# A change to a kernel

A Trainium2 kernel in raw Bass for eight cores. Each change is traced through the code before it is run; then its result is given, and at the end why.

## The inputs

From the reference program:

~~~python
kernel_name = 'mk_sandwich_d1_jaxref_1024_ff3187'
def setup_inputs(seed: int = 0):
    np.random.seed(seed)
    _w = jnp.asarray
    def _L0_attn_setup():
        import jax, jax.numpy as jnp
        import numpy as np
        B, S, H, HS, BLK = (4, 4096, 16, 1024, 64)
        D = HS // H
        key = jax.random.key(seed)
        ks = jax.random.split(key, 7)
        s = np.float32(1.0 / np.sqrt(HS))
        return {'hidden_states': jax.random.normal(ks[0], (B, S, HS), jnp.float32), 'Wq': jax.random.normal(ks[1], (HS, HS), jnp.float32) * s, 'bq': jax.random.normal(ks[2], (HS,), jnp.float32) * s, 'Wk': jax.random.normal(ks[3], (HS, HS), jnp.float32) * s, 'bk': jax.random.normal(ks[4], (HS,), jnp.float32) * s, 'Wv': jax.random.normal(ks[5], (HS, HS), jnp.float32) * s, 'bv': jax.random.normal(ks[6], (HS,), jnp.float32) * s}
    _L0_attn_in = _L0_attn_setup()
    def _L0_ffn_setup():
        import jax, jax.numpy as jnp
        import numpy as np
        DIM = 1024
        HIDDEN = 3072
        SCALE = 1.0 / 127.0
        def _dequant(w_int, dtype):
            return w_int.astype(dtype) * jnp.asarray(SCALE, dtype)
        key = jax.random.key(seed)
        k_x, k_g, k_u, k_d = jax.random.split(key, 4)
        x = jax.random.normal(k_x, (4, 2048, DIM), dtype=jnp.float32)
        w_gate = jax.random.randint(k_g, (HIDDEN, DIM), -127, 128, dtype=jnp.int32)
        w_up = jax.random.randint(k_u, (HIDDEN, DIM), -127, 128, dtype=jnp.int32)
        w_down = jax.random.randint(k_d, (DIM, HIDDEN), -127, 128, dtype=jnp.int32)
        return {'x': x, 'w_gate': w_gate, 'w_up': w_up, 'w_down': w_down}
    _L0_ffn_in = _L0_ffn_setup()
    _d = {
        "L0_attn_hidden_states": _L0_attn_in["hidden_states"],
        "L0_attn_Wq": _L0_attn_in["Wq"],
        "L0_attn_bq": _L0_attn_in["bq"],
        "L0_attn_Wk": _L0_attn_in["Wk"],
        "L0_attn_bk": _L0_attn_in["bk"],
        "L0_attn_Wv": _L0_attn_in["Wv"],
        "L0_attn_bv": _L0_attn_in["bv"],
        "L0_ffn_w_gate": _L0_ffn_in["w_gate"],
        "L0_ffn_w_up": _L0_ffn_in["w_up"],
        "L0_ffn_w_down": _L0_ffn_in["w_down"],
    }
    _x0 = _d["L0_attn_hidden_states"]
    _d["L0_attn_hidden_states"] = jax.random.normal(jax.random.fold_in(jax.random.key(seed), 1), (8, 4096, 1024), dtype=_x0.dtype)
    del _x0
    return _d
~~~

## The kernel

This version passes the check below.

~~~python
import numpy as np
import concourse.bass as bass
import concourse.mybir as mybir
from concourse.bass_utils import run_bass_kernel_spmd
F32 = mybir.dt.float32
BF16 = mybir.dt.bfloat16
I32 = mybir.dt.int32
AF = mybir.ActivationFunctionType
ALU = mybir.AluOpType
S = 4096
DM = 1024
H = 16
FF = 3072
NT = S // 128
NCH = S // 512
NU = 8
NHC = FF // 128
QSCALE = 0.125
DQ = float(np.float32(1.0 / 127.0))
S2 = DQ * DQ
EPS = 1e-5
VW = H * 65
BAND = [(2, 0, 0, 1, 1, 4), (2, 1, 0, 3, 5, 3), (2, 1, 3, -1, 0, 1),
        (3, 0, 0, 2, 3, 4), (3, 1, 0, 4, 7, 1), (3, 1, 1, 0, 0, 3)]
BW = 21 * 64
PW = 2 * (512 + 512 + BW)
WHERE = {(0, -1): 576, (0, 0): 1088, (0, 1): 0, (1, 0): 1216, (1, 1): 128, (1, 2): 640,
         (2, 1): 256, (2, 2): 768, (2, 3): 320, (3, 2): 896, (3, 3): 448, (3, 4): 960}
WQKV, MID, KV, PQ, TOP = 0, 49152, 98304, 147456, 172032
class Eng:
    def __init__(self, e, sem):
        self.e, self.sem, self.n, self.seen = e, sem, 0, {}
    def sig(self, instr):
        instr.then_inc(self.sem, 1)
        self.n += 1
        return self.sem, self.n
    def need(self, *tokens):
        for t in tokens:
            if t is not None and self.seen.get(id(t[0]), 0) < t[1]:
                self.e.wait_ge(t[0], t[1])
                self.seen[id(t[0])] = t[1]
class Dma:
    def __init__(self, nc, name):
        self.sem, self.n = nc.alloc_semaphore(name), 0
    def sig(self, instr):
        instr.then_inc(self.sem, 16)
        self.n += 16
        return self.sem, self.n
def build_nc():
    nc = bass.Bass("TRN2", target_bir_lowering=False)
    def dram_in(name, shape, dtype):
        return nc.dram_tensor(name, shape, dtype, kind="ExternalInput").ap()
    x_in = dram_in("x_in", [S, DM], F32)
    wq_d = dram_in("wq", [NU, 128, 1024], F32)
    wk_d = dram_in("wk", [NU, 128, 1024], F32)
    wv_d = dram_in("wv", [2, 128, 4096], F32)
    bq_d = dram_in("bq", [128, NU], F32)
    bk_d = dram_in("bk", [128, NU], F32)
    bv_d = dram_in("bv", [1, DM], F32)
    wgT_d = dram_in("wgT", [NHC, 128, 1024], I32)
    wuT_d = dram_in("wuT", [NHC, 128, 1024], I32)
    wdT_d = dram_in("wdT", [NHC, 128, 1024], I32)
    out_d = nc.dram_tensor("out", [S, DM], F32, kind="ExternalOutput").ap()
    attn_d = nc.dram_tensor("attn_d", [S, DM], F32, kind="Internal").ap()
    x1_d = nc.dram_tensor("x1_d", [S, DM], F32, kind="Internal").ap()
    wgb_d = nc.dram_tensor("wgb_d", [NHC, 128, 1024], BF16, kind="Internal").ap()
    wub_d = nc.dram_tensor("wub_d", [NHC, 128, 1024], BF16, kind="Internal").ap()
    wdb_d = nc.dram_tensor("wdb_d", [NHC, 128, 1024], BF16, kind="Internal").ap()
    te, dv, ac, po, sy = nc.tensor, nc.vector, nc.scalar, nc.gpsimd, nc.sync
    TE = Eng(te, nc.alloc_semaphore("s_te"))
    DV = Eng(dv, nc.alloc_semaphore("s_dv"))
    AC = Eng(ac, nc.alloc_semaphore("s_ac"))
    PO = Eng(po, nc.alloc_semaphore("s_po"))
    SY = Eng(sy, None)
    base = (nc.sbuf_base + 31) // 32 * 32
    def at(name, off, cols, dtype):
        return nc.alloc_sbuf_tensor_at(name, [128, cols], dtype, offset=base + off)
    wk_sb = at("wk_sb", WQKV, 8192, BF16)
    wv_sb = at("wv_sb", WQKV + 16384, 8192, BF16)
    wq_sb = at("wq_sb", WQKV + 32768, 8192, BF16)
    xTs = [at("xT%d" % i, MID + o, 4096, BF16) for i, o in enumerate((0, 32768, 8192))]
    xst = at("xst", MID + 16384, 3 * DM, F32)
    xn = at("xn", MID + 28672, 2 * DM, BF16)
    bv_rep = at("bv_rep", MID + 40960, DM, F32)
    qg = at("qg", MID + 45056, 1024, BF16)
    kg = at("kg", MID + 47104, 1024, BF16)
    kt = at("kt", KV, 3 * 4096, BF16)
    v_sb = at("v_sb", KV + 24576, 11 * VW, BF16)
    pb = at("pb", PQ, 2 * PW, BF16)
    qb = at("qb", PQ + 4 * PW, 2 * 512, BF16)
    wst = at("wst", TOP, 4 * 1024, F32)
    gacc = at("gacc", TOP + 8192, VW, F32)
    ast = at("ast", TOP + 32768, 3 * 512, F32)
    wg_sb = at("wg_sb", WQKV, NHC * 1024, BF16)
    wu_sb = at("wu_sb", MID, NHC * 1024, BF16)
    wd_sb = at("wd_sb", KV, NHC * 1024, BF16)
    hsw = at("hsw", PQ, NHC * 512, BF16)
    x2T = at("x2T", TOP, 2 * 4096, BF16)
    xx = at("xx", TOP + 16384, 2 * DM, F32)
    attn = at("attn", TOP + 24576, DM, F32)
    xn2 = at("xn2", TOP + 28672, DM, BF16)
    sgb = at("sgb", TOP + 30720, 2 * 512, BF16)
    x1r = at("x1r", TOP + 34816, DM, F32)
    ident = at("ident_sb", TOP + 38912, 128, BF16)
    small = at("small", TOP + 39168, 160, F32)
    bqs, bk = small[:, 0:8], small[:, 8:16]
    mhalf = small[:, 16:17]
    rzs = [small[:, 17 + i * 8:25 + i * 8] for i in range(3)]
    def st_(k):
        return small[:, 49 + k * 12:61 + k * 12]
    def mv_(k):
        return small[:, 109 + k * 2:111 + k * 2]
    def sc_(k, i):
        return small[:, 119 + k * 4 + i:120 + k * 4 + i]
    ps = nc.alloc_psum_tensor("ps", [128, 8 * 512], F32)
    rot, pc, psS = ps[:, 0:1024], ps[:, 1024:2048], ps[:, 2048:4096]
    gp, upp, yp = ps[:, 0:1024], ps[:, 1024:2048], ps[:, 2048:4096]
    tok = {}
    def stats(k, src, scale):
        st, mv = st_(k), mv_(k)
        dv.bn_stats(st[:, 0:6], src[:, 0:512])
        DV.need(DV.sig(dv.bn_stats(st[:, 6:12], src[:, 512:1024])))
        DV.need(DV.sig(dv.bn_aggr(mv, st)))
        t = DV.sig(dv.tensor_scalar(sc_(k, 0), mv[:, 1:2], scale, EPS, ALU.mult, ALU.add))
        PO.need(t, tok["mhalf"])
        return PO.sig(po.tensor_tensor(sc_(k, 1), sc_(k, 0), mhalf, ALU.pow))
    def normalise(k, out, src):
        return DV.sig(dv.tensor_scalar(out, src, mv_(k)[:, 0:1], sc_(k, 1),
                                       ALU.subtract, ALU.mult))
    d_x = [Dma(nc, "d_x%d" % i) for i in range(6)]
    d_xt = [Dma(nc, "d_xt%d" % i) for i in range(4)]
    d_wq = [Dma(nc, "d_wq%d" % i) for i in range(4)]
    d_wv = [Dma(nc, "d_wv%d" % i) for i in range(2)]
    d_small, d_pc = Dma(nc, "d_small"), Dma(nc, "d_pc")
    d_bv = Dma(nc, "d_bv")
    d_as = [Dma(nc, "d_as%d" % i) for i in range(3)]
    def x_at(t):
        if t in (3, 4, 5):
            return (xx[:, 0:DM], xx[:, DM:2 * DM], attn[:])[t - 3]
        return xst[:, (t % 3) * DM:(t % 3 + 1) * DM]
    def x_load(t):
        SY.need(tok.get(("xn", t - 6 if t < 9 else t - 3)))
        tok["x", t] = d_x[t if t < 6 else t % 3].sig(sy.dma_start(
            x_at(t), x_in[t * 128:(t + 1) * 128, :]))
    d_ws = [Dma(nc, "d_ws%d" % i) for i in range(4)]
    def wst_at(u):
        return wst[:, u % 4 * 1024:(u % 4 + 1) * 1024]
    def wst_load(u):
        SY.need(tok.get(("wk", u - 4)))
        tok["wst", u] = d_ws[u % 4].sig(sy.dma_start(wst_at(u), wk_d[u]))
    for u in range(3):
        x_load(2 * u)
        x_load(2 * u + 1)
        wst_load(u)
    tok["mhalf"] = DV.sig(dv.memset(mhalf, -0.5))
    PO.need(PO.sig(po.memset(ident[:], 1.0)))
    tok["id"] = PO.sig(po.affine_select(ident[:], ident[:], [[-1, 128]], ALU.is_equal, 0.0,
                                        base=0, channel_multiplier=1))
    for i in range(2):
        zeros = pb[:, i * PW + 2048:(i + 1) * PW].rearrange("p (h e) -> p h e", h=2)
        po.memset(zeros[:, :, 0:1280].rearrange("p h (g e) -> p h g e", g=4)[:, :, :, 0:64], 0.0)
        po.memset(zeros[:, :, 1280:BW], 0.0)
    tok["ones"] = PO.sig(po.memset(v_sb[:, 64:11 * VW:65], 1.0))
    def w_load(name, d_w, w_sb, w_d, i):
        tok[name, 2 * i] = tok[name, 2 * i + 1] = d_w[i].sig(po.dma_start(
            w_sb[:, i * 2048:(i + 1) * 2048].rearrange("p (u e) -> p u e", u=2),
            w_d[2 * i:2 * i + 2].rearrange("u p e -> p u e")))
    def wk_cast(u):
        out = wk_sb[:, u * 1024:(u + 1) * 1024]
        if u < 3:
            AC.need(tok["wst", u])
            tok["wk", u] = AC.sig(ac.activation(out, wst_at(u), AF.Identity))
        else:
            DV.need(tok["wst", u])
            tok["wk", u] = DV.sig(dv.tensor_copy(out, wst_at(u)))
    def wq_load(i):
        w_load("wq", d_wq, wq_sb, wq_d, i)
    def wv_load(n):
        tok["wv", n] = d_wv[n].sig(po.dma_start(wv_sb[:, n * 4096:(n + 1) * 4096], wv_d[n]))
    d_small.sig(ac.dma_start(bqs, bq_d))
    t_small = d_small.sig(ac.dma_start(bk, bk_d))
    AC.need(tok["mhalf"])
    ac.activation(sc_(0, 3), mhalf, AF.Exp)
    def ln1_a(t):
        DV.need(tok["x", t], tok.get(("xn", t - 2)))
        tok["r0", t] = stats(3 + t % 2, x_at(t), 1.0)
    def ln1_b(t):
        DV.need(tok["r0", t], tok.get(("xTr", t - 2)))
        tok["xn", t] = normalise(3 + t % 2, xn[:, (t % 2) * DM:(t % 2 + 1) * DM], x_at(t))
        if 6 <= t < NT - 3:
            x_load(t + 3)
    def xT_tile(t):
        return xTs[t // 4 % 3].rearrange("p (d k) -> p d k", d=8)[
            :, :, t % 4 * 128:(t % 4 + 1) * 128]
    def xT_dma(t):
        SY.need(tok["xn", t], tok.get(("qmm", t // 4 - 3)))
        tok["xT", t] = tok["xTr", t] = d_xt[t % 4].sig(sy.dma_start_transpose(
            xT_tile(t), xn[:, (t % 2) * DM:(t % 2 + 1) * DM]))
    def xT_pe(t):
        bank = psS[:, (t % 4) * 512:(t % 4 + 1) * 512].bitcast(BF16)
        TE.need(tok["xn", t], tok["id"], tok.get(("xT", t - 4)))
        for d in range(8):
            mm = te.transpose(bank[:, d * 128:(d + 1) * 128],
                              xn[:, (t % 2) * DM + d * 128:(t % 2) * DM + (d + 1) * 128], ident[:])
        tok["xTr", t] = t_t = TE.sig(mm)
        AC.need(t_t)
        tok["xT", t] = AC.sig(ac.activation(
            xT_tile(t), bank.rearrange("p (d k) -> p d k", d=8), AF.Identity))
    rot_free, rot_n = [None, None], [0]
    def rot_bank():
        b = rot_n[0] % 2
        rot_n[0] += 1
        TE.need(rot_free[b])
        return b, rot[:, b * 512:(b + 1) * 512]
    def v_slot(t):
        return 10 if t == 0 else (t - 1) % 10
    def xT_sl(c, dc, lo, w):
        return xTs[c % 3][:, dc * 512 + lo:dc * 512 + lo + w]
    def q_buf(c, u):
        o = (c * NU + u) % 2 * 512
        return qb[:, o:o + 512]
    def qk_group(c, u, name, w_sb, between=None):
        b, bank = rot_bank()
        TE.need(tok[name, u], *(tok["xT", 4 * c + j] for j in range(4)))
        for dc in range(8):
            if dc == 4 and between is not None:
                between()
            mm = te.matmul(bank, w_sb[:, u * 1024 + dc * 128:u * 1024 + (dc + 1) * 128],
                           xT_sl(c, dc, 0, 512), start=(dc == 0), stop=(dc == 7))
        return b, bank, TE.sig(mm)
    def k_group(c, u):
        b, bank, t = qk_group(c, u, "wk", wk_sb)
        AC.need(t, t_small)
        o = (c % 3) * 4096 + u * 512
        if c == 0:
            ac.activation(kg[:, u * 128:(u + 1) * 128], bank[:, 0:128], AF.Identity,
                          bias=bk[:, u:u + 1], scale=1.0)
        rot_free[b] = tok["k", c, u] = AC.sig(ac.activation(
            kt[:, o:o + 512], bank, AF.Identity, bias=bk[:, u:u + 1], scale=1.0))
    def k_half(p, u):
        c, h = p // 2, p % 2
        b, bank = rot_bank()
        TE.need(tok["wk", u], tok["xT", 2 * p], tok["xT", 2 * p + 1])
        for dc in range(8):
            mm = te.matmul(bank[:, 0:256], wk_sb[:, u * 1024 + dc * 128:u * 1024 + (dc + 1) * 128],
                           xT_sl(c, dc, h * 256, 256), start=(dc == 0), stop=(dc == 7))
        AC.need(TE.sig(mm), t_small)
        if p == 0:
            ac.activation(kg[:, u * 128:(u + 1) * 128], bank[:, 0:128], AF.Identity,
                          bias=bk[:, u:u + 1], scale=1.0)
        o = c * 4096 + u * 512 + h * 256
        rot_free[b] = tok["k", c, u] = AC.sig(ac.activation(
            kt[:, o:o + 256], bank[:, 0:256], AF.Identity, bias=bk[:, u:u + 1], scale=1.0))
    def q_group(c, u, between=None):
        b, bank, t = qk_group(c, u, "wq", wq_sb, between)
        tok["qmm", c] = t
        DV.need(t, tok["bqs"])
        if c == 0:
            dv.tensor_scalar(qg[:, u * 128:(u + 1) * 128], bank[:, 0:128],
                             QSCALE, bqs[:, u:u + 1], ALU.mult, ALU.add)
        rot_free[b] = tok["q", c, u] = DV.sig(dv.tensor_scalar(
            q_buf(c, u), bank, QSCALE, bqs[:, u:u + 1],
            ALU.mult, ALU.add))
    def v_group(c, j, n):
        t = 4 * c + j
        b, bank = rot_bank()
        TE.need(tok["wv", n], tok["xT", t])
        for dc in range(8):
            mm = te.matmul(bank, xT_sl(c, dc, j * 128, 128),
                           wv_sb[:, n * 4096 + dc * 512:n * 4096 + (dc + 1) * 512],
                           start=(dc == 0), stop=(dc == 7))
        t_v = TE.sig(mm)
        tok["vmm", c] = t_v
        DV.need(t_v, tok["bv"], tok["ones"])
        o = v_slot(t) * VW + n * 520
        rot_free[b] = tok["v", t, n] = DV.sig(dv.tensor_tensor(
            v_sb[:, o:o + 520].rearrange("p (h e) -> p h e", e=65)[:, :, 0:64],
            bank.rearrange("p (h e) -> p h e", e=64),
            bv_rep[:, n * 512:(n + 1) * 512].rearrange("p (h e) -> p h e", e=64), ALU.add))
    def k_tile(k, u, h):
        if k == 0:
            return kg[h * 64:h * 64 + 64, u * 128:u * 128 + 128]
        o = (k // 4 % 3) * 4096 + u * 512 + (k % 4) * 128
        return kt[h * 64:h * 64 + 64, o:o + 128]
    def v_tile(t, u, h):
        o = v_slot(t) * VW + (2 * u + h) * 65
        return v_sb[:, o:o + 65]
    def p_unit(c, u, i):
        o = (c * NU + u) % 2 * PW + i * 1024
        return pb[:, o:o + 1024].rearrange("p (h e) -> p h e", h=2)
    def p_band(c, u):
        o = (c * NU + u) % 2 * PW + 2048
        return pb[:, o:o + 2 * BW].rearrange("p (h e) -> p h e", h=2)
    def p_groups(c, u, i):
        o = (i - 2) * 640 + 64
        return p_band(c, u)[:, :, o:o + 640].rearrange("p h (g e) -> p h g e", g=2)[:, :, :, 0:256]
    s_free = [None, None]
    def scores(c, u, i, buf):
        TE.need(s_free[buf], tok["k", c, u], tok["q", c, u], tok["q", 0, u])
        if i == 3 and c + 1 < NCH:
            TE.need(tok["k", c + 1, u])
        sp = psS[:, buf * 1024:(buf + 1) * 1024]
        q = q_buf(c, u)
        if i == 0:
            pieces = [(j * 128, 4 * c + j, qg[:, u * 128:(u + 1) * 128], 128) for j in range(4)]
        elif i == 1:
            pieces = [(0, 0, q, 512)]
        else:
            pieces = [(g * 256 + b * 64, 4 * c + k, q[:, qf * 64:(qf + n) * 64], n * 64)
                      for unit, g, b, k, qf, n in BAND if unit == i and 0 < 4 * c + k < NT]
        for col, k, qs, w in pieces:
            for h in (0, 1):
                mm = te.matmul(sp[:, h * 512 + col:h * 512 + col + w], k_tile(k, u, h),
                               qs[h * 64:h * 64 + 64, :], start=True, stop=True)
        tok["s", c, u] = t_s = TE.sig(mm)
        AC.need(t_s)
        if i < 2:
            s_free[buf] = tok["p", c, u, i] = AC.sig(ac.activation(
                p_unit(c, u, i), sp.rearrange("p (h e) -> p h e", h=2), AF.Exp))
            return
        pg, sg = p_groups(c, u, i), sp.rearrange("p (h g e) -> p h g e", h=2, g=2)
        lo = min(p[0] for p in pieces if p[0] >= 256) - 256
        hi = max(p[0] + p[3] for p in pieces) - 256
        for a, b in ((0, lo), (hi, 256)):
            if a < b:
                ac.activation(pg[:, :, 0, a:b], sg[:, :, 0, a:b], AF.Exp)
        s_free[buf] = tok["p", c, u, i] = AC.sig(ac.activation(
            pg[:, :, :, lo:hi], sg[:, :, :, lo:hi], AF.Exp))
        for row, col in ((64, 0), (0, 192)):
            PO.need(tok["p", c, u, i], (PO.sem, PO.n))
            tok["m", c, u] = PO.sig(po.memset(pg[row:row + 64, :, :, col:col + 64], 0.0))
            PO.need(tok["m", c, u])
    as_n = [0]
    def to_attn(n, heads, src, dst):
        par = as_n[0] % 3
        as_n[0] += 1
        w = n * heads
        rz = rzs[par][:, 0:w].rearrange("p (h t) -> p h t", h=heads)
        DV.need(tok.get(("as", par)), tok.get(("ns", par)))
        DV.need(DV.sig(dv.reciprocal(rz, src[:, :, :, 64])))
        a = ast[:, par * 512:par * 512 + w * 64]
        tok["ns", par] = t_n = DV.sig(dv.tensor_tensor(
            a.rearrange("p (t h e) -> p h t e", h=heads, e=64), src[:, :, :, 0:64],
            rz.rearrange("p h (t o) -> p h t o", o=1).to_broadcast([128, heads, n, 64]), ALU.mult))
        SY.need(t_n)
        tok["as", par] = d_as[par].sig(sy.dma_start(
            dst, a.rearrange("p (t e) -> p t e", t=n)))
        return t_n
    def pv(c, u):
        TE.need(tok.get("ctx"), tok["p", c, u, 1], tok["m", c, u])
        TE.need(*(tok["v", t, u // 4] for t in range(max(4 * c - 1, 0), min(4 * c + 5, NT))),
                tok["v", 0, u // 4])
        j0 = 1 if c == 0 else 0
        for h in (0, 1):
            for j in range(j0, 4):
                o = pc[:, h * 512 + j * 65:h * 512 + (j + 1) * 65]
                keys = [k for k in (j - 1, j, j + 1) if 0 < 4 * c + k < NT]
                te.matmul(o, p_unit(c, u, 1)[:, h, j * 128:(j + 1) * 128], v_tile(0, u, h),
                          start=True, stop=False)
                for k in keys:
                    w = WHERE[j, k]
                    mm = te.matmul(o, p_band(c, u)[:, h, w:w + 128], v_tile(4 * c + k, u, h),
                                   start=False, stop=(k == keys[-1]))
            for j in range(4):
                mm = te.matmul(pc[:, h * 512 + 260:h * 512 + 325],
                               p_unit(c, u, 0)[:, h, j * 128:(j + 1) * 128],
                               v_tile(4 * c + j, u, h), start=(j == 0), stop=(j == 3))
        DV.need(TE.sig(mm))
        src = pc.rearrange("p (h x) -> p h x", h=2)[:, :, j0 * 65:260].rearrange(
            "p h (t e) -> p h t e", e=65)
        to_attn(4 - j0, 2, src, attn_d.rearrange("(t p) e -> p t e", p=128)[
            :, 4 * c + j0:4 * c + 4, u * 128:(u + 1) * 128])
        tok["attn", c] = tuple(tok.get(("as", i)) for i in range(3))
        part = pc.rearrange("p (h x) -> p h x", h=2)[:, :, 260:325]
        g = gacc[:, u * 130:(u + 1) * 130].rearrange("p (h e) -> p h e", h=2)
        if c == 0:
            ins = dv.tensor_copy(g, part)
        else:
            DV.need(tok["g", c - 1, u])
            ins = dv.tensor_tensor(g, part, g, ALU.add)
        tok["ctx"] = tok["g", c, u] = DV.sig(ins)
    order = [1, 2, 3, 4, 5, 6, 7, 0]
    tiles = [4 * c + j for c in order for j in range(4)]
    d_at, d_xt2 = Dma(nc, "d_at"), [Dma(nc, "d_xt2%d" % i) for i in range(4)]
    d_xx = [Dma(nc, "d_xx%d" % i) for i in range(2)]
    d_xs = [Dma(nc, "d_xs%d" % i) for i in range(2)]
    def ln_load(i):
        t = tiles[i]
        SY.need(*tok["attn", t // 4])
        SY.need(tok.get(("x1", i - 1)), tok.get(("xfree", i - 2)), tok.get(("x1st", i - 2)))
        tok["at", i] = d_at.sig(sy.dma_start(attn[:], attn_d[t * 128:(t + 1) * 128, :]))
        tok["xx", i] = d_xx[i % 2].sig(sy.dma_start(
            xx[:, (i % 2) * DM:(i % 2 + 1) * DM], x_in[t * 128:(t + 1) * 128, :]))
    def ln_b(i):
        DV.need(tok["at", i])
        tok["r1", i] = stats(0, attn, 1.0)
    def ln_c(i):
        t = tiles[i]
        xs = xx[:, (i % 2) * DM:(i % 2 + 1) * DM]
        DV.need(tok["r1", i], tok["xx", i])
        DV.need(normalise(0, attn[:], attn[:]))
        tok["x1", i] = DV.sig(dv.tensor_add(xs, xs, attn[:]))
        PO.need(tok["x1", i])
        tok["x1st", i] = d_xs[i % 2].sig(po.dma_start(x1_d[t * 128:(t + 1) * 128, :], xs))
    def ln_d(i):
        DV.need(tok["x1", i])
        tok["r2", i] = stats(1, xx[:, (i % 2) * DM:(i % 2 + 1) * DM], 1.0)
    def ln_e(i):
        n, j = i // 4, i % 4
        DV.need(tok["r2", i], tok.get(("x2T", i - 1)))
        tok["xfree", i] = normalise(1, xn2[:], xx[:, (i % 2) * DM:(i % 2 + 1) * DM])
        SY.need(tok["xfree", i], tok.get(("gu", n - 2)))
        if n == 1:
            SY.need(tok["gdone"])
        tok["x2T", i] = d_xt2[j].sig(sy.dma_start_transpose(
            x2T[:, (n % 2) * 4096:(n % 2 + 1) * 4096].rearrange(
                "p (d k) -> p d k", d=8)[:, :, j * 128:(j + 1) * 128], xn2[:]))
    ln_steps = (ln_b, ln_c, ln_d, ln_e)
    casts = [(w[i], wb[i]) for w, wb in ((wgT_d, wgb_d), (wuT_d, wub_d), (wdT_d, wdb_d))
             for i in range(NHC)]
    d_wf = [Dma(nc, "d_wf%d" % i) for i in range(NHC // 2)]
    d_wd = [Dma(nc, "d_wd%d" % i) for i in range(NHC // 2)]
    def ffn_load(i, w_sb, w_d, d):
        return d[i].sig(po.dma_start(
            w_sb[:, i * 2048:(i + 1) * 2048].rearrange("p (u e) -> p u e", u=2),
            w_d[2 * i:2 * i + 2].rearrange("u p e -> p u e")))
    def gate_up_load(i):
        ffn_load(i, wg_sb, wgb_d, d_wf)
        tok["wf", i] = ffn_load(i, wu_sb, wub_d, d_wf)
    def ln_two(p):
        t = 2 * p
        ln1_a(t)
        ln1_a(t + 1)
        ln1_b(t)
        ln1_b(t + 1)
    ln_two(0)
    x_load(6)
    x_load(7)
    wk_cast(0)
    xT_pe(0)
    xT_pe(1)
    k_half(0, 0)
    wst_load(3)
    wst_load(4)
    ln_two(1)
    xT_pe(2)
    wk_cast(1)
    wst_load(5)
    k_half(0, 1)
    xT_pe(3)
    for u in (0, 1):
        k_half(1, u)
    ln_two(2)
    xT_pe(4)
    wk_cast(2)
    wst_load(6)
    for p in (0, 1):
        k_half(p, 2)
    xT_pe(5)
    for u in range(3):
        k_half(2, u)
    ln_two(3)
    for u in range(3, 5):
        wk_cast(u)
    wst_load(7)
    tok["bv"] = d_bv.sig(sy.dma_start(bv_rep[:], bv_d.to_broadcast([128, DM])))
    x_load(8)
    for u in range(5, NU):
        wk_cast(u)
    PO.need(tok["wst", 6])
    for n in range(2):
        wv_load(n)
    for i in range(4):
        wq_load(i)
    DV.need(t_small)
    tok["bqs"] = DV.sig(dv.tensor_scalar(bqs, bqs, QSCALE, None, ALU.mult))
    xT_pe(6)
    for p in range(3):
        k_half(p, 3)
    xT_pe(7)
    for p in range(3):
        k_half(p, 4)
    for u in range(5):
        k_half(3, u)
    for u in range(5, NU):
        for c in (0, 1):
            k_group(c, u)
    for n in range(2):
        for j in range(4):
            v_group(0, j, n)
    q_group(0, 0)
    slots = [(c, u) for c in range(NCH) for u in range(NU)]
    v_order = [(0, 0), (1, 0), (2, 0), (0, 1), (1, 1), (2, 1), (3, 0), (3, 1)]
    for n, (c, u) in enumerate(slots):
        more = c + 1 < NCH
        scores(c, u, 0, 0)
        scores(c, u, 1, 1)
        if more and c > 0:
            k_group(c + 1, u)
        few = c in (0, NCH - 1) and n + 1 < len(slots)
        if few and c:
            q_group(*slots[n + 1], lambda: scores(c, u, 2, 0))
            scores(c, u, 3, 1)
        elif n + 1 < len(slots):
            q_group(*slots[n + 1])
            if few:
                scores(c, u, 2, 0)
                scores(c, u, 3, 1)
        if n >= 1:
            pv(*slots[n - 1])
        if not few:
            scores(c, u, 2, 0)
            scores(c, u, 3, 1)
        if more:
            v_group(c + 1, *v_order[u])
        if c + 2 < NCH:
            t = 4 * (c + 2)
            for f, j in (((ln1_a, 0),), ((ln1_b, 0), (xT_dma, 0), (ln1_a, 1)),
                         ((ln1_b, 1), (xT_dma, 1)), ((ln1_a, 2),),
                         ((ln1_b, 2), (xT_dma, 2), (ln1_a, 3)),
                         ((ln1_b, 3), (xT_dma, 3)), (), ())[u]:
                f(t + j)
        if 3 <= c < 7 and u == 0 or n == 61:
            ln_load(c - 3)
        if 3 <= c < 7 and 2 <= u < 6:
            ln_steps[u - 2](c - 3)
        for w, wb in casts[max(n - 8, 0) * 3 // 2:max(n - 7, 0) * 3 // 2]:
            tok["cast"] = d_pc.sig(po.dma_start(wb, w))
        if not more:
            PO.need(tok["cast"], tok["k", 7, 7], tok["vmm", 7], tok["qmm", 6], tok["xT", NT - 1])
            gate_up_load(u)
    d_xr, d_out, d_end = Dma(nc, "d_xr"), Dma(nc, "d_out"), Dma(nc, "d_end")
    def y_load(i):
        t = tiles[i]
        SY.need(tok.get(("out", i - 1)), tok["x1st", i])
        return d_xr.sig(sy.dma_start(x1r[:], x1_d[t * 128:(t + 1) * 128, :]))
    def y_scale():
        DV.need(DV.sig(dv.tensor_scalar(sc_(2, 2), sc_(2, 1), S2, None, ALU.mult)))
        return DV.sig(dv.scalar_tensor_tensor(sc_(2, 3), mv_(2)[:, 0:1], -1.0, sc_(2, 2),
                                              ALU.mult, ALU.mult))
    def y_tail(i):
        t = tiles[i]
        ys = yp[:, (i % 2) * 1024:(i % 2 + 1) * 1024]
        t_x1 = y_load(i)
        DV.need(tok["y", i])
        DV.need(stats(2, ys, S2 * S2))
        AC.need(y_scale())
        t_n = AC.sig(ac.activation(ys, ys, AF.Identity, bias=sc_(2, 3), scale=sc_(2, 2)))
        DV.need(t_n, t_x1)
        tok["yf", i] = DV.sig(dv.tensor_add(x1r[:], x1r[:], ys))
        PO.need(tok["yf", i])
        tok["out", i] = d_out.sig(po.dma_start(out_d[t * 128:(t + 1) * 128, :], x1r[:]))
    def y_last(i):
        t = tiles[i]
        ys = yp[:, (i % 2) * 1024:(i % 2 + 1) * 1024]
        t_x1 = y_load(i)
        st, mv = st_(2), mv_(2)
        for half in (0, 1):
            cols = slice(half * 512, (half + 1) * 512)
            for hc in range(NHC):
                mm = te.matmul(ys[:, cols], hsw[:, hc * 512 + 384:(hc + 1) * 512],
                               wd_sb[:, hc * DM + half * 512:hc * DM + (half + 1) * 512],
                               start=(hc == 0), stop=(hc == NHC - 1))
            DV.need(TE.sig(mm))
            t_st = DV.sig(dv.bn_stats(st[:, half * 6:half * 6 + 6], ys[:, cols]))
        DV.need(t_st)
        DV.need(DV.sig(dv.bn_aggr(mv, st)))
        PO.need(DV.sig(dv.tensor_scalar(sc_(2, 0), mv[:, 1:2], S2 * S2, EPS, ALU.mult, ALU.add)))
        DV.need(PO.sig(po.tensor_tensor(sc_(2, 1), sc_(2, 0), mhalf, ALU.pow)))
        t_s = y_scale()
        AC.need(t_s)
        t_n = AC.sig(ac.activation(ys[:, 512:1024], ys[:, 512:1024], AF.Identity,
                                   bias=sc_(2, 3), scale=sc_(2, 2)))
        DV.need(t_s)
        DV.need(DV.sig(dv.tensor_scalar(ys[:, 0:512], ys[:, 0:512], mv[:, 0:1], sc_(2, 2),
                                        ALU.subtract, ALU.mult)), t_x1)
        for half in (0, 1):
            cols = slice(half * 512, (half + 1) * 512)
            SY.need(DV.sig(dv.tensor_add(x1r[:, cols], x1r[:, cols], ys[:, cols])))
            tok["out", i] = d_end.sig(sy.dma_start(out_d[t * 128:(t + 1) * 128, cols],
                                                   x1r[:, cols]))
            DV.need(t_n)
    def gate(g):
        n, hc = g // NHC, g % NHC
        xTn = x2T[:, (n % 2) * 4096:(n % 2 + 1) * 4096]
        p2 = slice((g % 2) * 512, (g % 2 + 1) * 512)
        if g < 2:
            TE.need(rot_free[g])
        TE.need(*(tok["x2T", 4 * n + j] for j in range(4)))
        TE.need(tok.get(("sg", g - 2)), tok["wf", hc // 2])
        for dc in range(8):
            mm = te.matmul(gp[:, p2], wg_sb[:, hc * 1024 + dc * 128:hc * 1024 + (dc + 1) * 128],
                           xTn[:, dc * 512:(dc + 1) * 512], start=(dc == 0), stop=(dc == 7))
        tok["gate", g] = TE.sig(mm)
    def silu(g):
        p2 = slice((g % 2) * 512, (g % 2 + 1) * 512)
        AC.need(tok["gate", g], tok.get(("hu", g - 2)))
        tok["sg", g] = AC.sig(ac.activation(sgb[:, p2], gp[:, p2], AF.Silu, scale=DQ))
    def up(g):
        n, hc = g // NHC, g % NHC
        xTn = x2T[:, (n % 2) * 4096:(n % 2 + 1) * 4096]
        p2 = slice((g % 2) * 512, (g % 2 + 1) * 512)
        TE.need(tok.get(("hu", g - 2)), tok["ctx"])
        for dc in range(8):
            mm = te.matmul(upp[:, p2], wu_sb[:, hc * 1024 + dc * 128:hc * 1024 + (dc + 1) * 128],
                           xTn[:, dc * 512:(dc + 1) * 512], start=(dc == 0), stop=(dc == 7))
        tok["gu", n] = t_u = TE.sig(mm)
        if g >= 2:
            silu(g)
        DV.need(tok["sg", g], t_u)
        tok["hu", g] = DV.sig(dv.tensor_tensor(hsw[:, hc * 512:(hc + 1) * 512],
                                               upp[:, p2], sgb[:, p2], ALU.mult))
    gate(0)
    silu(0)
    gate(1)
    silu(1)
    pv(7, 7)
    gate(2)
    up(0)
    up(1)
    PO.need(tok["s", 7, 7], tok["gu", 0])
    def tile0_out():
        for i in range(2):
            tok["gdone"] = to_attn(1, 8, gacc[:, i * 520:(i + 1) * 520].rearrange(
                "p (h t e) -> p h t e", t=1, e=65), attn_d[0:128, i * 512:(i + 1) * 512].rearrange(
                "p (t e) -> p t e", t=1))
        tok["attn", 0] = tuple(tok["as", i] for i in range(3))
        SY.need(*tok["attn", 0])
    for n in range(NCH):
        for hc in range(NHC):
            g = NHC * n + hc
            if g >= 3:
                gate(g)
            if g >= 2:
                up(g)
            if g == 3:
                tile0_out()
            i, step = 4 * (n + 1) + hc // 6, hc % 6
            if n + 1 < NCH and 1 <= step < 5:
                ln_steps[step - 1](i)
                if step == 3 and i + 1 < NT:
                    ln_load(i + 1)
            if n == 0 and 2 <= hc < 6:
                gate_up_load(hc + 6)
            elif n == 0 and 6 <= hc < 18:
                tok["wd", hc - 6] = ffn_load(hc - 6, wd_sb, wdb_d, d_wd)
        for tt in range(4):
            i = 4 * n + tt
            ys = yp[:, (i % 2) * 1024:(i % 2 + 1) * 1024]
            TE.need(tok.get(("yf", i - 2)), *s_free)
            if i == NT - 1:
                y_last(i)
                break
            for hc in range(NHC):
                if tt == 0:
                    TE.need(tok["hu", NHC * n + hc], tok["wd", hc // 2])
                for half in (0, 1):
                    mm = te.matmul(ys[:, half * 512:(half + 1) * 512],
                                   hsw[:, hc * 512 + tt * 128:hc * 512 + (tt + 1) * 128],
                                   wd_sb[:, hc * DM + half * 512:hc * DM + (half + 1) * 512],
                                   start=(hc == 0), stop=(hc == NHC - 1))
            tok["y", i] = TE.sig(mm)
            y_tail(i)
    SY.need(tok["out", NT - 2], tok["out", NT - 1])
    return nc
def kernel(L0_attn_hidden_states, L0_attn_Wq, L0_attn_bq, L0_attn_Wk, L0_attn_bk,
           L0_attn_Wv, L0_attn_bv, L0_ffn_w_gate, L0_ffn_w_up, L0_ffn_w_down):
    def rows(w, n):
        w = np.asarray(w).reshape(n, 128, -1, 128)
        return np.ascontiguousarray(w.transpose(0, 3, 2, 1)).reshape(n, 128, -1)
    x = np.roll(np.asarray(L0_attn_hidden_states), 64, axis=1)
    shared = {
        "wq": rows(L0_attn_Wq, 8), "wk": rows(L0_attn_Wk, 8),
        "wv": np.ascontiguousarray(np.asarray(L0_attn_Wv).reshape(2, 512, 8, 128).transpose(
            0, 3, 2, 1)).reshape(2, 128, 4096),
        "bq": np.ascontiguousarray(np.asarray(L0_attn_bq).reshape(8, 128).T),
        "bk": np.ascontiguousarray(np.asarray(L0_attn_bk).reshape(8, 128).T),
        "bv": np.ascontiguousarray(np.asarray(L0_attn_bv)).reshape(1, DM),
        "wgT": rows(L0_ffn_w_gate, 24), "wuT": rows(L0_ffn_w_up, 24),
        "wdT": np.ascontiguousarray(np.asarray(L0_ffn_w_down).T).reshape(24, 128, 1024),
    }
    nc = build_nc()
    in_maps = [{"x_in": np.ascontiguousarray(x[b]), **shared} for b in range(8)]
    res = run_bass_kernel_spmd(nc, in_maps, core_ids=list(range(8)))
    return np.stack([np.roll(res.results[b]["out"], -64, axis=0) for b in range(8)], axis=0)
~~~

## The check

Each version is built for the chip and then run in the instruction-level simulator with its race detector on. The run must end, and the outputs must be finite and agree with the reference within bounds. A version can fail by a data race, a semaphore race, a deadlock, NaN or inf, wrong values, a read of memory that it has not written, or a refusal by the build. The simulator fills memory that was never written with NaN and refuses most reads of bytes that still belong to an earlier tile.

## Change 1, to the kernel above

~~~diff
--- before.py
+++ after.py
@@ -102,9 +102,10 @@
     sgb = at("sgb", TOP + 30720, 2 * 512, BF16)
     x1r = at("x1r", TOP + 34816, DM, F32)
     ident = at("ident_sb", TOP + 38912, 128, BF16)
-    small = at("small", TOP + 39168, 160, F32)
+    small = at("small", TOP + 39168, 184, F32)
     bqs, bk = small[:, 0:8], small[:, 8:16]
     mhalf = small[:, 16:17]
+    st4 = small[:, 160:184]
     rzs = [small[:, 17 + i * 8:25 + i * 8] for i in range(3)]
     def st_(k):
         return small[:, 49 + k * 12:61 + k * 12]
@@ -116,12 +117,12 @@
     rot, pc, psS = ps[:, 0:1024], ps[:, 1024:2048], ps[:, 2048:4096]
     gp, upp, yp = ps[:, 0:1024], ps[:, 1024:2048], ps[:, 2048:4096]
     tok = {}
-    def stats(k, src, scale):
+    def stats(k, src, eps=EPS):
         st, mv = st_(k), mv_(k)
         dv.bn_stats(st[:, 0:6], src[:, 0:512])
         DV.need(DV.sig(dv.bn_stats(st[:, 6:12], src[:, 512:1024])))
         DV.need(DV.sig(dv.bn_aggr(mv, st)))
-        t = DV.sig(dv.tensor_scalar(sc_(k, 0), mv[:, 1:2], scale, EPS, ALU.mult, ALU.add))
+        t = DV.sig(dv.tensor_scalar(sc_(k, 0), mv[:, 1:2], eps, None, ALU.add))
         PO.need(t, tok["mhalf"])
         return PO.sig(po.tensor_tensor(sc_(k, 1), sc_(k, 0), mhalf, ALU.pow))
     def normalise(k, out, src):
@@ -183,7 +184,7 @@
     ac.activation(sc_(0, 3), mhalf, AF.Exp)
     def ln1_a(t):
         DV.need(tok["x", t], tok.get(("xn", t - 2)))
-        tok["r0", t] = stats(3 + t % 2, x_at(t), 1.0)
+        tok["r0", t] = stats(3 + t % 2, x_at(t))
     def ln1_b(t):
         DV.need(tok["r0", t], tok.get(("xTr", t - 2)))
         tok["xn", t] = normalise(3 + t % 2, xn[:, (t % 2) * DM:(t % 2 + 1) * DM], x_at(t))
@@ -393,7 +394,7 @@
             xx[:, (i % 2) * DM:(i % 2 + 1) * DM], x_in[t * 128:(t + 1) * 128, :]))
     def ln_b(i):
         DV.need(tok["at", i])
-        tok["r1", i] = stats(0, attn, 1.0)
+        tok["r1", i] = stats(0, attn)
     def ln_c(i):
         t = tiles[i]
         xs = xx[:, (i % 2) * DM:(i % 2 + 1) * DM]
@@ -404,7 +405,7 @@
         tok["x1st", i] = d_xs[i % 2].sig(po.dma_start(x1_d[t * 128:(t + 1) * 128, :], xs))
     def ln_d(i):
         DV.need(tok["x1", i])
-        tok["r2", i] = stats(1, xx[:, (i % 2) * DM:(i % 2 + 1) * DM], 1.0)
+        tok["r2", i] = stats(1, xx[:, (i % 2) * DM:(i % 2 + 1) * DM])
     def ln_e(i):
         n, j = i // 4, i % 4
         DV.need(tok["r2", i], tok.get(("x2T", i - 1)))
@@ -534,18 +535,17 @@
         t = tiles[i]
         SY.need(tok.get(("out", i - 1)), tok["x1st", i])
         return d_xr.sig(sy.dma_start(x1r[:], x1_d[t * 128:(t + 1) * 128, :]))
-    def y_scale():
-        DV.need(DV.sig(dv.tensor_scalar(sc_(2, 2), sc_(2, 1), S2, None, ALU.mult)))
-        return DV.sig(dv.scalar_tensor_tensor(sc_(2, 3), mv_(2)[:, 0:1], -1.0, sc_(2, 2),
+    def y_bias():
+        return DV.sig(dv.scalar_tensor_tensor(sc_(2, 3), mv_(2)[:, 0:1], -1.0, sc_(2, 1),
                                               ALU.mult, ALU.mult))
     def y_tail(i):
         t = tiles[i]
         ys = yp[:, (i % 2) * 1024:(i % 2 + 1) * 1024]
         t_x1 = y_load(i)
         DV.need(tok["y", i])
-        DV.need(stats(2, ys, S2 * S2))
-        AC.need(y_scale())
-        t_n = AC.sig(ac.activation(ys, ys, AF.Identity, bias=sc_(2, 3), scale=sc_(2, 2)))
+        DV.need(stats(2, ys, EPS / (S2 * S2)))
+        AC.need(y_bias())
+        t_n = AC.sig(ac.activation(ys, ys, AF.Identity, bias=sc_(2, 3), scale=sc_(2, 1)))
         DV.need(t_n, t_x1)
         tok["yf", i] = DV.sig(dv.tensor_add(x1r[:], x1r[:], ys))
         PO.need(tok["yf", i])
@@ -554,32 +554,35 @@
         t = tiles[i]
         ys = yp[:, (i % 2) * 1024:(i % 2 + 1) * 1024]
         t_x1 = y_load(i)
-        st, mv = st_(2), mv_(2)
-        for half in (0, 1):
-            cols = slice(half * 512, (half + 1) * 512)
+        mv = mv_(2)
+        for k, (lo, hi) in enumerate(((0, 512), (512, 768), (768, 1024))):
             for hc in range(NHC):
-                mm = te.matmul(ys[:, cols], hsw[:, hc * 512 + 384:(hc + 1) * 512],
-                               wd_sb[:, hc * DM + half * 512:hc * DM + (half + 1) * 512],
+                mm = te.matmul(ys[:, lo:hi], hsw[:, hc * 512 + 384:(hc + 1) * 512],
+                               wd_sb[:, hc * DM + lo:hc * DM + hi],
                                start=(hc == 0), stop=(hc == NHC - 1))
             DV.need(TE.sig(mm))
-            t_st = DV.sig(dv.bn_stats(st[:, half * 6:half * 6 + 6], ys[:, cols]))
+            for q in range(lo, hi, 256):
+                t_st = DV.sig(dv.bn_stats(st4[:, q // 256 * 6:q // 256 * 6 + 6],
+                                          ys[:, q:q + 256]))
         DV.need(t_st)
-        DV.need(DV.sig(dv.bn_aggr(mv, st)))
-        PO.need(DV.sig(dv.tensor_scalar(sc_(2, 0), mv[:, 1:2], S2 * S2, EPS, ALU.mult, ALU.add)))
-        DV.need(PO.sig(po.tensor_tensor(sc_(2, 1), sc_(2, 0), mhalf, ALU.pow)))
-        t_s = y_scale()
-        AC.need(t_s)
+        t_mv = DV.sig(dv.bn_aggr(mv, st4))
+        DV.need(t_mv)
+        PO.need(DV.sig(dv.tensor_scalar(sc_(2, 0), mv[:, 1:2], EPS / (S2 * S2), None, ALU.add)))
+        t_s = PO.sig(po.tensor_tensor(sc_(2, 1), sc_(2, 0), mhalf, ALU.pow))
+        t_c = DV.sig(dv.tensor_scalar(ys[:, 0:512], ys[:, 0:512], mv[:, 0:1], None, ALU.subtract))
+        DV.need(t_s)
+        t_b = y_bias()
+        AC.need(t_b)
         t_n = AC.sig(ac.activation(ys[:, 512:1024], ys[:, 512:1024], AF.Identity,
-                                   bias=sc_(2, 3), scale=sc_(2, 2)))
-        DV.need(t_s)
-        DV.need(DV.sig(dv.tensor_scalar(ys[:, 0:512], ys[:, 0:512], mv[:, 0:1], sc_(2, 2),
-                                        ALU.subtract, ALU.mult)), t_x1)
-        for half in (0, 1):
-            cols = slice(half * 512, (half + 1) * 512)
-            SY.need(DV.sig(dv.tensor_add(x1r[:, cols], x1r[:, cols], ys[:, cols])))
-            tok["out", i] = d_end.sig(sy.dma_start(out_d[t * 128:(t + 1) * 128, cols],
-                                                   x1r[:, cols]))
-            DV.need(t_n)
+                                   bias=sc_(2, 3), scale=sc_(2, 1)))
+        DV.need(t_c, t_x1)
+        SY.need(DV.sig(dv.scalar_tensor_tensor(x1r[:, 0:512], ys[:, 0:512], sc_(2, 1),
+                                               x1r[:, 0:512], ALU.mult, ALU.add)))
+        d_end.sig(sy.dma_start(out_d[t * 128:(t + 1) * 128, 0:512], x1r[:, 0:512]))
+        DV.need(t_n)
+        SY.need(DV.sig(dv.tensor_add(x1r[:, 512:1024], x1r[:, 512:1024], ys[:, 512:1024])))
+        tok["out", i] = d_end.sig(sy.dma_start(out_d[t * 128:(t + 1) * 128, 512:1024],
+                                               x1r[:, 512:1024]))
     def gate(g):
         n, hc = g // NHC, g % NHC
         xTn = x2T[:, (n % 2) * 4096:(n % 2 + 1) * 4096]
@@ -625,7 +628,6 @@
                 "p (h t e) -> p h t e", t=1, e=65), attn_d[0:128, i * 512:(i + 1) * 512].rearrange(
                 "p (t e) -> p t e", t=1))
         tok["attn", 0] = tuple(tok["as", i] for i in range(3))
-        SY.need(*tok["attn", 0])
     for n in range(NCH):
         for hc in range(NHC):
             g = NHC * n + hc
~~~

### Trace

1. The diff, hunk by hunk.
 - `small` grows from 160 to 184 fp32 columns; `st4 = small[:, 160:184]` is new.
 - `stats(k, src, eps=EPS)`: the two-op `tensor_scalar` (mult, add) becomes a single add of `eps`.
 - `ln1_a`, `ln_b`, `ln_d`: the `1.0` argument goes.
 - `y_scale` becomes `y_bias`; `sc_(2, 2)` is dropped and `sc_(2, 1)` is the scale. `y_tail` passes `EPS / (S2 * S2)`.
 - `y_last`: column pieces (0,512), (512,768), (768,1024), `bn_stats` on 256-column blocks into `st4`, a split normalise, two stores on `d_end`.
 - `tile0_out`: `SY.need(*tok["attn", 0])` is removed.

2. Space. `small` starts at TOP + 39168 = 211200 and now takes 184*4 = 736 bytes, so it ends at 211936 above `base`, against 211840 before. The usable space is about 212,800 bytes, if counted from `base`, which leaves about 900. The printed lines do not give `nc.sbuf_base`; 96 bytes of growth is small. Nothing lies above `small`. Columns 119 to 138 hold `sc_`, so `st4` at 160 to 183 overlaps no other name.

3. Do `stats` and the scale keep their values? S2 = (1/127)^2 = 6.2e-5, S2*S2 = 3.84e-9, so eps = 1e-5 / 3.84e-9, about 2600. The old scale was S2 * (S2^2 var + EPS)^-0.5, which equals (var + EPS/S2^2)^-0.5. The bias is still -mean times scale. The three LN callers had scale 1.0, so their values are unchanged. The form `tensor_scalar(out, in, x, None, op)` takes one immediate and is legal on VectorE. Values agree.

4. Is `sc_(2, 1)` ordered for its new reader, ScalarE in `y_tail`? GpSimd writes it; `DV.need(stats(...))` waits for GpSimd; `y_bias` then signals, and `AC.need(y_bias())` waits for that. The chain holds. For the rewrite in the next tile, `DV.need(t_n, t_x1)` comes after the ScalarE read, and the next GpSimd write needs a later VectorE token. `sc_(2, 3)` is ordered in the same way. Closed.

5. `y_last`, i = 31: `ys` is `yp[:, 1024:2048]`, which is `ps` columns 3072 to 4095. At 512 fp32 per bank this is banks 6 and 7. Piece 0 fills bank 6. Piece 1 (512,768) fills columns 3584 to 3839 and piece 2 (768,1024) columns 3840 to 4095: both in bank 7.
 Does piece 2's `start` spoil piece 1? Piece 1's 24 matmuls have all been issued before it, and the Trainium skill's PSUM page says that a first matmul clears written-bits, not data. Piece 1's sums survive. Values are right on that point.

6. Does anything keep VectorE out of bank 7 while TensorE writes piece 2? After piece 1, `DV.need(TE.sig(mm))` makes VectorE wait for piece 1, and then `dv.bn_stats(st4[...], ys[:, q:q + 256])` with q = 512 reads bank 7 over 128 partitions. The loop on TensorE goes straight on to piece 2: `te.matmul(ys[:, 768:1024], ...)` with no `TE.need` in between. All operands of these matmuls are ready, so 24 matmuls of 256 columns run while `bn_stats` reads the same bank and the same quadrants.
 The Trainium skill's PSUM page states that a TensorE write and a VectorE read of one bank and quadrant at the same time is a collision, even at disjoint columns. The old loop used one bank per half, so its read of bank 6 met writes of bank 7 only. In the new one a bank conflict is open. This is a finding at the very end of the kernel.

7. The rest of `y_last`. `bn_aggr(mv, st4)` waits on `t_st`, the last of four `bn_stats`; 4 * 6 = 24 columns are all written, q//256 = 0, 1, 2, 3. The four blocks have 256 columns each, so the mean and variance are fair. `t_c` subtracts in bank 6 after `DV.need(t_mv)`, and ScalarE works in bank 7 afterwards. `scalar_tensor_tensor(x1r, ys, sc_(2,1), x1r)` has one PSUM tensor input; `DV.need(t_c, t_x1)` covers both data inputs and `DV.need(t_s)` the scalar. `DV.need(t_n)` precedes the last add. The stores each follow an `SY.need` on their add; `d_end` ends at 32, and `tok["out", 31]` is 32, as before. Closed.

8. The removed wait. Which memory did it guard? `ast` is at TOP + 32768 with three slots of 2048 bytes: slot 0 is 32768 to 34816, slot 1 is 34816 to 36864, slot 2 is 36864 to 38912. `x1r` is at TOP + 34816 for 4096 bytes, 34816 to 38912. So `x1r` lies exactly on slots 1 and 2.

9. Which slots does `tile0_out` use? `as_n` counts one per `to_attn`; `pv` runs 64 times, numbers 0 to 63. The two calls of `tile0_out` are 64 and 65, with `par` 64 % 3 = 1 and 65 % 3 = 2. Both stores read the bytes of `x1r`, on `d_as[1]` and `d_as[2]`.

10. Who waits for these two stores before the first write of `x1r`? The first write is `y_load(0)` in `y_tail(0)`: `SY.need(tok.get(("out", i - 1)), tok["x1st", i])`, where out -1 is None and `x1st` 0 is a GpSimd store from chunk 3's slots, long before. Between `tile0_out` (g = 3) and `y_load(0)` the sync queue runs:
 - `ln_load(5)` to `ln_load(8)`: tiles 9, 10, 11 and 12, so `tok["attn", 2]` and `tok["attn", 3]`, old counts;
 - `ln_e(4)` to `ln_e(7)`: `xfree` and `tok["gdone"]`. `gdone` is the VectorE token of the multiply that filled the slot, not the store's completion.
 The VectorE wait `tok.get(("as", par))` sits in `to_attn`, which is not called again. GpSimd, TensorE and ScalarE never wait on `d_as`.

11. Does `ln_load` for tile 0 cover it? `order` puts chunk 0 last, so `tok["attn", 0]` is first awaited by `ln_load(28)`, issued in FFN round n = 6, long after `y_load(0)`. That wait does protect the read of `attn_d` rows 0 to 127, so the DRAM side stays ordered. It comes too late for `x1r`.

12. Does the shared sync queue order the store's read before the load's write? The Trainium skill's DMA page says completion is not FIFO per issuing engine, that nothing orders DMAs across the 16 engines, and that the completion semaphore is the ordering a kernel has. It does say that within one queue of one engine an earlier descriptor has finished reading when a later one completes. That is weaker than a wait, since it speaks of the later one's completion and not of its first write. In time the load comes about 20 gate/up groups later, so the data would probably be intact; but no semaphore edge joins the two accesses, and a race detector judges by edges.

13. Weighing. No cycle of waits is added, values are algebraically the same, and no unwritten byte is read. Two unordered accesses remain: `y_load(0)` writing `x1r` over `ast` slots 1 and 2 while the tile 0 stores have no awaited completion, and `bn_stats` of columns 512 to 767 against TensorE writes of columns 768 to 1023 in bank 7. The first is met earlier and holds on every schedule, as no edge exists; the second is unordered too, and the code invites overlap. Both are of the same kind. The forecast is a data race, first on `x1r`/`ast`.

Verdict before the run: it fails with a data race (chance of passing: 5 in 100).

### Result

The version failed with a data race.

~~~text
PsumBankConflict: PSUM bank conflict (core 0): DVE READ(ps) and the earlier PE WRITE(ps) both use PSUM bank 7, partitions 0-31, and nothing orders them: the earlier instruction is PE instruction #10133 and engine DVE is only synchronized with PE instructions through #10112.
Prior Instruction I-16908 :  PE Matmult out=[dt.float32@ps_set+3840:[[4096, 128], [1, 256]]] in=[dt.bfloat16@wd_sb_63_set+21248:[[24576, 128], [1, 256]], dt.bfloat16@hsw_64_set+10624:[[12288, 128], [1, 128]]] start_tensor_calc=False stop_tensor_calc=False tile_size=(128, 128) tile_position=(0, 0) 
Current Instruction I-16887 : DVE BNStats out=[dt.float32@small_72_set+172:[[184, 128], [1, 6]]] in=[dt.float32@ps_set+3584:[[4096, 128], [1, 256]]]  update:S[s_dv]++1
~~~

## Trying a fix

Step 6 found this: PE instruction #10133 writes `ps+3840`, piece (768, 1024), while `bn_stats` reads `ps+3584`, piece (512, 768), both in bank 7, and DVE is synchronized only through #10112. The repair must give the two pieces separate banks, so that their overlap stays.

~~~diff
--- before.py
+++ after.py
@@ -556,7 +556,9 @@
         t_x1 = y_load(i)
         mv = mv_(2)
+        rest = upp.rearrange("p (b e) -> p b e", b=2)[:, :, 0:256]
         for k, (lo, hi) in enumerate(((0, 512), (512, 768), (768, 1024))):
+            piece = ys[:, 0:512] if k == 0 else upp[:, (k - 1) * 512:(k - 1) * 512 + 256]
             for hc in range(NHC):
-                mm = te.matmul(ys[:, lo:hi], hsw[:, hc * 512 + 384:(hc + 1) * 512],
+                mm = te.matmul(piece, hsw[:, hc * 512 + 384:(hc + 1) * 512],
                                wd_sb[:, hc * DM + lo:hc * DM + hi],
                                start=(hc == 0), stop=(hc == NHC - 1))
@@ -564,5 +566,5 @@
             for q in range(lo, hi, 256):
                 t_st = DV.sig(dv.bn_stats(st4[:, q // 256 * 6:q // 256 * 6 + 6],
-                                          ys[:, q:q + 256]))
+                                          piece[:, q - lo:q - lo + 256]))
         DV.need(t_st)
         t_mv = DV.sig(dv.bn_aggr(mv, st4))
@@ -574,5 +576,5 @@
         t_b = y_bias()
         AC.need(t_b)
-        t_n = AC.sig(ac.activation(ys[:, 512:1024], ys[:, 512:1024], AF.Identity,
+        t_n = AC.sig(ac.activation(rest, rest, AF.Identity,
                                    bias=sc_(2, 3), scale=sc_(2, 1)))
         DV.need(t_c, t_x1)
@@ -581,5 +583,6 @@
         d_end.sig(sy.dma_start(out_d[t * 128:(t + 1) * 128, 0:512], x1r[:, 0:512]))
         DV.need(t_n)
-        SY.need(DV.sig(dv.tensor_add(x1r[:, 512:1024], x1r[:, 512:1024], ys[:, 512:1024])))
+        x1h = x1r[:, 512:1024].rearrange("p (b e) -> p b e", b=2)
+        SY.need(DV.sig(dv.tensor_add(x1h, x1h, rest)))
         tok["out", i] = d_end.sig(sy.dma_start(out_d[t * 128:(t + 1) * 128, 512:1024],
                                                x1r[:, 512:1024]))
~~~

The pieces now fill banks 6, 2 and 3, so each `bn_stats` reads a bank that TensorE has left. Banks 2 and 3 are free: TensorE awaited every `hu` token of the last round at tile 28. The normalise and add take both banks through one view of 2 by 256 columns. The remaining risk is the `x1r` overlap of steps 8 to 12: both DMAs use the sync queue, and likely the same ring per partition, which orders the load's write after the store's read. Chance of passing: 82 in 100.

The patched version passed the check.

The run confirms that separate banks for the two last pieces end the conflict; the patched version was not run on a chip. The patch cures the fault and adds no wait, so `bn_stats` of one piece may still overlap the matmuls of the next. It gives up only the in-place layout in `ys`, for `upp`'s two banks. The removed wait stays removed, and the check asks for no other mending.

## Why change 1 failed

The deciding rule is in the Trainium skill's PSUM page and is enforced by the check: two engines on one bank and quadrant at once collide, even at disjoint columns. Before the change each half filled a bank of its own, so `bn_stats` of the first half met writes of another bank, and that of the second followed the last matmul. A chip would be harmed where the two accesses overlap (not run): the colliding reader mostly gets wrong data.

The trace in hindsight. The outcome was right, but the cause ranked first was wrong; step 6 found the reported one.

Step 12 is false where it says "no semaphore edge joins the two accesses"; the waits listed in step 10 are there, but it leaves out what `xfree` carries. `ln_load(5)` follows `tile0_out()` on the sync queue; `ln_b(5)` waits for its `attn` load, and `SY.need(tok["xfree", i])` for i = 5 brings that to the sync engine before `y_load(0)`. By the Trainium skill's DMA page a later descriptor's completion means that earlier ones on its queue and engine have finished reading, and all these transfers span 128 partitions, so 16 engines. Within one ring a later packet's write also comes after an earlier packet's read, so step 12's doubt about the "first write" does not hold there.

Step 13's "holds on every schedule, as no edge exists" falls with it. Step 11 also misplaces `ln_load(28)`: i + 1 = 28 at hc = 21 falls in round n = 5, not n = 6, which is still long after `y_load(0)`. The patched version also lacks `SY.need(*tok["attn", 0])` and passed, which settles the checker's side.

To carry over. When a matmul output is cut into pieces smaller than a 2 KiB PSUM bank, check that no other engine reads or writes one piece while TensorE still writes another in the same bank and quadrant. For a removed wait that guarded a DMA's read, follow completions of later transfers on the same queue and engines before calling it unordered.
